# A change to a kernel

A Trainium2 kernel in Tile for eight cores. Each change is traced through the code before it is run; then its result is given, and at the end why.

## The inputs

From the reference program:

~~~python
kernel_name = 'mk_metaformer_d1_conv_nhwc768_r4_41262d'
~~~

The reference program's inputs, by name, type and shape, before any split over the cores:

~~~text
x: bfloat16 [4, 32, 32, 192]
L0_conv_Wq: bfloat16 [192, 192]
L0_conv_bq: bfloat16 [192]
L0_conv_Wk: bfloat16 [192, 192]
L0_conv_bk: bfloat16 [192]
L0_conv_Wv: bfloat16 [192, 192]
L0_conv_bv: bfloat16 [192]
L0_conv_Wp: bfloat16 [192, 192]
L0_conv_bp: bfloat16 [192]
L0_conv_rel_h: bfloat16 [63, 16]
L0_conv_rel_w: bfloat16 [63, 16]
L0_ffn_w1: bfloat16 [768, 192]
L0_ffn_b1: bfloat16 [768]
L0_ffn_alpha_w1: bfloat16 [768]
L0_ffn_alpha_a1: bfloat16 [192]
L0_ffn_w2: bfloat16 [192, 768]
L0_ffn_b2: bfloat16 [192]
L0_ffn_alpha_w2: bfloat16 [192]
L0_ffn_alpha_a2: bfloat16 [768]
~~~

## The kernel

This version passes the check below.

~~~python
import concourse.bass as bass
from concourse import mybir
F32 = mybir.dt.float32
BF = mybir.dt.bfloat16
I8 = mybir.dt.int8
I32 = mybir.dt.int32
ACT = mybir.ActivationFunctionType
OP = mybir.AluOpType
AX = mybir.AxisListType
ET = mybir.EngineType
def input_shard_spec():
    return {"x": (("core_a", "core_b"), None, None, None)}
def win(ap, dims):
    return bass.AP(ap.tensor, ap.offset, [list(ap.ap[0])] + [list(d) for d in dims])
def kernel(tc, ins, outs):
    nc = tc.nc
    pe, dve, act, pool = nc.tensor, nc.vector, nc.scalar, nc.gpsimd
    from contextlib import ExitStack
    with ExitStack() as es:
        sb = es.enter_context(tc.tile_pool(name="sb", bufs=1))
        wk = es.enter_context(tc.tile_pool(name="wk", bufs=2))
        pp = es.enter_context(tc.tile_pool(name="pp", bufs=8))
        psM = es.enter_context(tc.tile_pool(name="psM", bufs=1, space=bass.MemoryType.PSUM))
        Mb = psM.tile([128, 512], F32, name="Mb")
        Ob = psM.tile([128, 512], F32, name="Ob")
        def M_view(rows, dt, *dims):
            n = 1
            for d in dims:
                n *= d
            v = Mb[0:rows, :] if dt == F32 else Mb[0:rows, :].bitcast(dt)
            names = "abc"[:len(dims)]
            return v[:, 0:n].rearrange(f"p ({' '.join(names)}) -> p {' '.join(names)}", **dict(zip(names, dims)))
        es.enter_context(tc.manual_schedule(engines={ET.PE, ET.Activation, ET.DVE}))
        xin = ins["x"].rearrange("b h w c -> (b h w) c")
        x = sb.tile([128, 8, 192], BF, name="x")
        xv = xin.rearrange("(p j) c -> p j c", j=8)
        nc.sync.dma_start(out=x[:, 0:4, :], in_=xv[:, 0:4, :])
        nc.scalar.dma_start(out=x[:, 4:8, :], in_=xv[:, 4:8, :])
        act.preload_act_table_set("natural_log_exp_and_others")
        def cload(name, shape, src, eng=nc.sync):
            t = sb.tile(shape, BF, name=name)
            eng.dma_start(out=t[:], in_=src)
            return t
        wq_s = cload("wq_s", [96, 2, 192], ins["L0_conv_Wq"].rearrange("(k p) n -> p k n", p=96))
        rel_s = sb.tile([63, 2, 16], BF, name="rel_s")
        nc.sync.dma_start(out=rel_s[:, 0, :], in_=ins["L0_conv_rel_w"][:, :])
        nc.sync.dma_start(out=rel_s[:, 1, :], in_=ins["L0_conv_rel_h"][:, :])
        wk_s = cload("wk_s", [96, 2, 192], ins["L0_conv_Wk"].rearrange("(k p) n -> p k n", p=96))
        ppid = nc.tensor.partition_id()
        phalf = pe.snap((ppid % 2) * 512)
        poff = pe.snap(16 - (ppid % 2) * 16)
        warm = sb.tile([128, 512], BF, name="warm")
        dve.memset(warm[:].bitcast(I32), 0)
        wqp = sb.tile([128, 2, 12, 32], BF, name="wqp")
        wkp = sb.tile([128, 2, 12, 32], BF, name="wkp")
        wv = sb.tile([128, 2, 192], BF, name="wv")
        dve.memset(wqp[:].bitcast(I32), 0)
        nc.sync.dma_start(out=wqp[112:113, 1, :, 0:16], in_=ins["L0_conv_bq"].rearrange("(o h c) -> o h c", o=1, c=16))
        dve.memset(wv[96:128, 1, :].bitcast(I32), 0)
        nc.sync.dma_start(out=wv[0:96], in_=ins["L0_conv_Wv"].rearrange("(k p) n -> p k n", p=96))
        nc.sync.dma_start(out=wv[112:113, 1, :], in_=ins["L0_conv_bv"][None, :])
        io = sb.tile([128, 128], I32, name="io")
        pool.iota(io[:], [[1, 128]], base=128, channel_multiplier=-1)
        ioj = sb.tile([63, 63], I32, name="ioj")
        pool.iota(ioj[:], [[1, 63]], base=0, channel_multiplier=1)
        pool.memset(wkp[:].bitcast(I32), 0)
        rhw = sb.tile([63, 2, 4, 128], BF, name="rhw")
        pool.memset(rhw[:].bitcast(I32), 0)
        xnT = sb.tile([128, 2, 1024], BF, name="xnT")
        ident = sb.tile([128, 128], BF, name="ident")
        dve.tensor_single_scalar(ident[:], io[:], 128.0, OP.is_equal)
        j62 = sb.tile([63, 63], BF, name="j62")
        dve.tensor_single_scalar(j62[:], ioj[:], 62.0, OP.is_equal)
        io2 = sb.tile([128, 128], I32, name="io2")
        dve.tensor_single_scalar(io2[:], io[:], 31, OP.bitwise_and)
        i32t = sb.tile([128, 128], BF, name="i32t")
        dve.tensor_single_scalar(i32t[:], io2[:], 0.0, OP.is_equal)
        wbh = sb.tile([128, 32, 4, 32], BF, name="wbh")
        idv = ident[:].rearrange("p (h c) -> p h c", c=32)[:, :, 0:16].unsqueeze(1).to_broadcast([128, 16, 4, 16])
        dve.tensor_copy(wbh[:, 0:16, :, 0:16], idv)
        e112 = sb.tile([128, 1], F32, name="e112")
        dve.tensor_copy(e112[:], ident[:, 112:113])
        xc = xnT[96:128, 1, :].rearrange("p (r a w) -> p r a w", r=2, a=16)
        idk = ident[96:128, 96:112]
        eps6 = sb.tile([128, 1], F32, name="eps6")
        dve.memset(eps6[:], 1e-6)
        eps5 = sb.tile([128, 1], F32, name="eps5")
        dve.memset(eps5[:], 1e-5)
        spid = nc.sync.partition_id()
        shalf = spid % 2
        xo = sb.tile([128, 2, 2, 192], BF, name="xo")
        nc.sync.dma_start(out=xo[:], in_=xin[bass.ds(shalf * 512, 512), :].rearrange("(c p j) n -> p c j n", c=2, j=2))
        w1 = cload("w1", [128, 6, 192], ins["L0_ffn_w1"].rearrange("(p k) c -> p k c", k=6))
        w2 = cload("w2", [96, 2, 768], ins["L0_ffn_w2"].rearrange("(p k) n -> p k n", k=2))
        aw1 = cload("aw1", [128, 6], ins["L0_ffn_alpha_w1"].rearrange("(p k) -> p k", k=6))
        b1 = cload("b1", [128, 6], ins["L0_ffn_b1"].rearrange("(p k) -> p k", k=6))
        aw2 = cload("aw2", [96, 2], ins["L0_ffn_alpha_w2"].rearrange("(p k) -> p k", k=2))
        def bload(name, n):
            return cload(name, [128, n], ins[name][None, :].to_broadcast([128, n]))
        wp = sb.tile([128, 3, 192], BF, name="wp")
        pool.memset(wp[:].bitcast(I32), 0)
        for h in range(4):
            nc.sync.dma_start(out=wp[32 * h:32 * h + 16, :, :],
                              in_=ins["L0_conv_Wp"].rearrange("(g h c) n -> h c g n", h=4, c=16)[h])
        bp = bload("L0_conv_bp", 192)
        b2 = bload("L0_ffn_b2", 192)
        aw2b = bload("L0_ffn_alpha_w2", 192)
        aa1 = bload("L0_ffn_alpha_a1", 192)
        aa2 = bload("L0_ffn_alpha_a2", 768)
        psP = tc.tile_pool(name="psP", bufs=1, space=bass.MemoryType.PSUM)
        pP = psP.__enter__()
        def P_tile(i, shape=(128, 512), dt=F32):
            return pP.tile(list(shape), dt, name=f"P{i}", tag=f"P{i}")
        def warmup(n, w=512):
            for i in range(n):
                pe.matmul(Ob[:, 0:w], lhsT=warm[:, 0:128], rhs=warm[:, 0:w], start=True, stop=True)
        warmup(10)
        for h in range(4):
            pool.tensor_copy(rhw[:, :, h, 32 * h:32 * h + 16], rel_s[:])
        pool.tensor_copy(wqp[0:96, :, :, 0:16], wq_s[:].rearrange("p k (h c) -> p k h c", c=16))
        pool.tensor_copy(wkp[0:96, :, :, 0:16], wk_s[:].rearrange("p k (h c) -> p k h c", c=16))
        pool.tensor_scalar(wkp[96:128, 1, :, 16:32], idk.unsqueeze(1).to_broadcast([32, 12, 16]), 4.0, None, OP.mult)
        pool.tensor_copy(wbh[:, 16:32, :, 0:16], idv)
        trw = sb.tile([128, 4, 64], BF, name="trw")
        trh = sb.tile([128, 4, 48], BF, name="trh")
        wbw = sb.tile([128, 32, 128], BF, name="wbw")
        def rel_tables():
            tt = P_tile(4)
            tw = tt[:, 0:256].rearrange("p (h a) -> p h a", a=64)
            th = tt[:, 256:448].rearrange("p (h a) -> p h a", a=48)
            for h in range(4):
                pe.matmul(tw[:, h, 0:63], lhsT=rhw[:, 0, h, :], rhs=j62[:], start=True, stop=True)
            for h in range(4):
                pe.matmul(th[:, h, 0:47], lhsT=rhw[:, 1, h, :], rhs=j62[:, bass.ds(poff, 47)], start=True, stop=True)
            act.copy(trh[:, :, 0:47], th[:, :, 0:47])
            act.copy(trw[:, :, 0:63], tw[:, :, 0:63])
            for h in range(4):
                pool.tensor_copy(wbh[:, :, h, 16:32], win(trh[:, h, 0:1], [[1, 32], [1, 16]]))
        def rel_windows(h):
            dve.tensor_copy(wbw[:, :, 32 * h:32 * h + 32], win(trw[:, h, 0:1], [[1, 32], [1, 32]]))
        def ln_tiles(n, name):
            return (sb.tile([128, n, 6], F32, name="st" + name), sb.tile([128, n, 2], F32, name="mv" + name),
                    sb.tile([128, 3, n], F32, name="rn" + name))
        def ln_stats(L, src, js):
            for j in js:
                dve.bn_stats(L[0][:, j, :], src(j))
            for j in js:
                dve.bn_aggr(L[1][:, j, :], L[0][:, j:j + 1, :])
        def ln_rstd(L, eps):
            act.activation(L[2][:, 0], L[1][:, :, 1], ACT.Ln, bias=eps[:])
            act.activation(L[2][:, 1], L[2][:, 0], ACT.Exp, scale=-0.5)
        def ln_shift(L, extra=None):
            rs, nb = L[2][:, 1], L[2][:, 2]
            if extra is not None:
                dve.tensor_scalar(rs, rs, extra, None, OP.mult)
            dve.scalar_tensor_tensor(nb, L[1][:, :, 0], -1.0, rs, OP.mult, OP.mult)
            return rs, nb
        xn = sb.tile([128, 8, 192], BF, name="xn")
        xnTv = xnT[0:96].rearrange("c k (p j) -> c k j p", j=8)
        LA = [ln_tiles(4, f"a{q}") for q in range(2)]
        def norm_x(q, jj, eng):
            rs, nb = LA[q][2][:, 1], LA[q][2][:, 2]
            j = 4 * q + jj
            if eng is act:
                act.activation(xn[:, j, :], x[:, j, :], ACT.Identity, bias=nb[:, jj:jj + 1], scale=rs[:, jj:jj + 1])
            else:
                dve.tensor_scalar(xn[:, j, :], x[:, j, :], rs[:, jj:jj + 1], nb[:, jj:jj + 1], OP.mult, OP.add)
        def transpose_x(tp, q, jj):
            for k in range(2):
                pe.transpose(tp[k][:, jj, :], xn[:, 4 * q + jj, 96 * k:96 * k + 96], ident[:])
        ln_stats(LA[0], lambda j: x[:, j, :], range(4))
        dve.tensor_scalar(xc, idk.unsqueeze(1).unsqueeze(3).to_broadcast([32, 2, 16, 32]), e112[96:128, :], None, OP.add)
        ln_rstd(LA[0], eps6)
        rel_tables()
        ln_stats(LA[1], lambda j: x[:, 4 + j, :], range(2))
        ln_shift(LA[0])
        tp0 = [P_tile(i, (96, 4, 128), BF) for i in (0, 1)]
        tp1 = [P_tile(i, (96, 4, 128), BF) for i in (2, 3)]
        norm_x(0, 3, act)
        for jj in range(2):
            norm_x(0, jj, dve)
        ln_stats(LA[1], lambda j: x[:, 4 + j, :], range(2, 4))
        ln_rstd(LA[1], eps6)
        norm_x(0, 2, dve)
        ln_shift(LA[1])
        norm_x(1, 3, act)
        for jj in range(4):
            transpose_x(tp0, 0, jj)
            warmup(1)
        for jj in range(3):
            norm_x(1, jj, dve)
        act.copy(xnTv[:, 0, 0:4, :], tp0[0][:])
        rel_windows(0)
        for jj in range(4):
            transpose_x(tp1, 1, jj)
            warmup(1)
        dve.tensor_copy(xnTv[:, 1, 0:4, :], tp0[1][:])
        act.copy(xnTv[:, 0, 4:8, :], tp1[0][:])
        dve.tensor_copy(xnTv[:, 1, 4:8, :], tp1[1][:])
        rel_windows(1)
        rel_windows(2)
        KA = (96, 113)
        qg = sb.tile([128, 3, 512], BF, name="qg")
        kg = sb.tile([128, 3, 1024], BF, name="kg")
        vp = sb.tile([128, 8, 12, 32], BF, name="vp")
        qh = [sb.tile([128, 3, 512], BF, name=f"qh{i}") for i in range(2)]
        qw = sb.tile([128, 3, 512], BF, name="qw")
        pool.memset(vp[:, :, :, 16:32], 1.0)
        qga = qg[:].rearrange("p g (a w) -> p g a w", w=32)
        qwa = qw[:].rearrange("p g (a w) -> p g w a", w=32)
        def mm_q(ps, g):
            for k in range(2):
                pe.matmul(ps, lhsT=wqp[0:KA[k], k, 4 * g:4 * g + 4, :],
                          rhs=xnT[0:KA[k], k, bass.ds(phalf, 512)], start=k == 0, stop=k == 1)
        def mm_k(ps, g, i):
            for k in range(2):
                pe.matmul(ps, lhsT=wkp[0:KA[k], k, 4 * g:4 * g + 4, :], rhs=xnT[0:KA[k], k, 512 * i:512 * i + 512],
                          start=k == 0, stop=k == 1)
        def mm_h(ps, g, i):
            v = ps[:, :].rearrange("p (a w) -> p a w", w=32)
            for a in range(16):
                pe.matmul(v[:, a, :], lhsT=wbh[:, 16 * i + 15 - a, :, :], rhs=qga[:, g, a, :], start=True, stop=True)
        def mm_w(ps, g):
            v = ps[:, :].rearrange("p (w a) -> p w a", a=16)
            for w in range(32):
                pe.matmul(v[:, w, :], lhsT=wbw[:, 31 - w, :], rhs=qga[:, g, :, w], start=True, stop=True)
        def mm_v(ps, b):
            for i in range(2):
                for k in range(2):
                    pe.matmul(ps[:, 192 * i:192 * i + 192], lhsT=xnT[0:KA[k], k, 128 * (b + i):128 * (b + i) + 128],
                              rhs=wv[0:KA[k], k, :], start=k == 0, stop=k == 1)
        def out_w(g, ps):
            dve.tensor_copy(qwa[:, g], ps[:, :].rearrange("p (w a) -> p w a", a=16))
        def out_v(b, ps):
            dve.tensor_copy(vp[:, b:b + 2, :, 0:16], ps[:, 0:384].rearrange("p (b h c) -> p b h c", b=2, c=16))
        q0, k0, k1, h0, h1, w0 = (P_tile(i) for i in range(6))
        mm_q(q0[:], 0)
        mm_k(k0[:], 0, 0)
        dve.tensor_copy(qg[:, 0], q0[:])
        act.mul(kg[:, 0, 0:512], k0[:], 0.25)
        mm_v(Mb, 0)
        mm_v(Ob, 2)
        mm_h(h0[:], 0, 0)
        rel_windows(3)
        mm_w(w0[:], 0)
        act.copy(qh[0][:, 0], h0[:])
        out_w(0, w0[:])
        mm_k(k1[:], 0, 1)
        mm_h(h1[:], 0, 1)
        act.mul(kg[:, 0, 512:1024], k1[:], 0.25)
        out_v(0, Mb)
        out_v(2, Ob)
        dve.tensor_copy(qh[1][:, 0], h1[:])
        psP.__exit__(None, None, None)
        psS = es.enter_context(tc.tile_pool(name="psS", bufs=2, space=bass.MemoryType.PSUM, reuse_waits="tile"))
        def S_tile(shape=(128, 3, 512), dt=F32):
            return psS.tile(list(shape), dt, name="S", tag="S")
        def job_q(g):
            mm_q(Mb[:, :], g)
            dve.tensor_copy(qg[:, g], Mb[:, :])
        def job_k(g, i):
            mm_k(Mb[:, :], g, i)
            dve.tensor_scalar(kg[:, g, 512 * i:512 * i + 512], Mb[:, :], 0.25, None, OP.mult)
        def job_h(g, i):
            mm_h(Mb, g, i)
            dve.tensor_copy(qh[i][:, g], Mb[:, :])
        def job_w(g):
            mm_w(Mb, g)
            out_w(g, Mb)
        def job_v(b):
            mm_v(Mb, b)
            out_v(b, Mb)
        W = {}
        def prep_scalars():
            a1 = sb.tile([128, 4], F32, name="a1")
            dve.tensor_reduce(a1[:, 0:1], aa1[:], AX.X, OP.add)
            dve.tensor_reduce(a1[:, 1:2], aa2[:], AX.X, OP.add)
            dve.tensor_scalar(a1[:, 0:1], a1[:, 0:1], 1.0 / 192, None, OP.mult)
            dve.tensor_scalar(a1[:, 1:2], a1[:, 1:2], 1.0 / 768, None, OP.mult)
            dve.reciprocal(a1[:, 2:4], a1[:, 0:2])
            a1m, a2m, W["ia1"], W["ia2"] = (a1[:, i:i + 1] for i in range(4))
            W["s1"] = sb.tile([128, 6], F32, name="s1")
            dve.tensor_scalar(W["s1"][:], aw1[:], a1m, None, OP.mult)
            W["b1"] = sb.tile([128, 6], F32, name="b1f")
            dve.tensor_copy(W["b1"][:], b1[:])
            W["gam"] = sb.tile([128, 192], F32, name="gam")
            dve.tensor_scalar(W["gam"][:], aw2b[:], a2m, None, OP.mult)
            lim = sb.tile([128, 4], F32, name="lim")
            dve.tensor_scalar(lim[:, 0:1], W["ia2"], 10.0, None, OP.mult)
            dve.tensor_scalar(lim[:, 1:2], W["ia2"], -10.0, None, OP.mult)
            dve.tensor_tensor(lim[:, 2:3], lim[:, 0:1], lim[:, 1:2], OP.max)
            dve.tensor_tensor(lim[:, 3:4], lim[:, 0:1], lim[:, 1:2], OP.min)
            dve.tensor_scalar(lim[:, 0:1], lim[:, 2:3], 7.0, None, OP.min)
            W["hi"] = lim[:, 0:1]
            lo8 = sb.tile([128, 1], I8, name="lo8")
            dve.tensor_scalar(lo8[:], lim[:, 3:4], -8.0, None, OP.max)
            dve.tensor_copy(lim[:, 1:2], lo8[:])
            W["lo"] = lim[:, 1:2]
            W["iaw1"] = sb.tile([128, 6], F32, name="iaw1")
            dve.reciprocal(W["iaw1"][:], aw1[:])
            W["iaw2"] = sb.tile([96, 2], F32, name="iaw2")
            dve.reciprocal(W["iaw2"][:], aw2[:])
            W["xr"] = sb.tile([128, 2, 2, 192], F32, name="xr")
            pool.tensor_tensor(W["xr"][:], xo[:], bp[:].unsqueeze(1).unsqueeze(1).to_broadcast([128, 2, 2, 192]), OP.add)
        w18 = sb.tile([128, 6, 192], I8, name="w18")
        wq1 = sb.tile([128, 6, 192], BF, name="wq1")
        w28 = sb.tile([96, 2, 768], I8, name="w28")
        wq2 = sb.tile([96, 2, 768], BF, name="wq2")
        wq1T = sb.tile([96, 2, 6, 128], BF, name="wq1T")
        wq2T = sb.tile([128, 6, 192], BF, name="wq2T")
        wq2v = wq2[:].rearrange("p c (h k) -> p c k h", k=6)
        wq2Tv = wq2T[:].rearrange("p k (d c) -> p c k d", c=2)
        def prep_w1(i):
            for k in (3 * i, 3 * i + 1, 3 * i + 2):
                dve.tensor_scalar(w18[:, k], w1[:, k], W["iaw1"][:, k:k + 1], None, OP.mult)
            dve.tensor_scalar(wq1[:, 3 * i:3 * i + 3], w18[:, 3 * i:3 * i + 3], 7.0, -8.0, OP.min, OP.max)
        def prep_w2(c):
            dve.tensor_scalar(w28[:, c], w2[:, c], W["iaw2"][:, c:c + 1], None, OP.mult)
            dve.tensor_scalar(wq2[:, c], w28[:, c], 7.0, -8.0, OP.min, OP.max)
        def job_w1t(c):
            m = M_view(96, BF, 6, 128)
            for k in range(6):
                pe.transpose(m[:, k, :], wq1[:, k, 96 * c:96 * c + 96], ident[:])
            dve.tensor_copy(wq1T[:, c], m)
        def job_w2t(c):
            m = M_view(128, BF, 6, 96)
            for k in range(6):
                pe.transpose(m[:, k, :], wq2v[:, c, k, :], ident[0:96, 0:96])
            dve.tensor_copy(wq2Tv[:, c], m)
        on = sb.tile([128, 3, 512], BF, name="on")
        onv = on[:].rearrange("p g (c t j) -> p g c j t", c=2, j=2)
        t_ = sb.tile([128, 2, 2, 192], F32, name="t_")
        tb = sb.tile([128, 2, 2, 192], F32, name="tb")
        xq8 = sb.tile([128, 2, 2, 192], I8, name="xq8")
        xq = sb.tile([128, 2, 2, 192], BF, name="xq")
        xqT = sb.tile([96, 2, 2, 256], BF, name="xqT")
        hq = sb.tile([128, 2, 6, 256], BF, name="hq")
        yo = sb.tile([128, 2, 2, 192], BF, name="yo")
        yf = sb.tile([128, 2, 2, 192], F32, name="yf")
        LB = [ln_tiles(2, f"b{c}") for c in range(2)]
        def tail_proj(c):
            m = M_view(128, F32, 2, 192)
            for j in range(2):
                for g in range(3):
                    pe.matmul(m[:, j], lhsT=onv[:, g, c, j, :], rhs=wp[:, g, :], start=g == 0, stop=g == 2)
            for j in range(2):
                dve.tensor_tensor(t_[:, c, j], m[:, j], W["xr"][:, c, j], OP.add)
            pool.tensor_tensor(tb[:, c], t_[:, c], b2[:].unsqueeze(1).to_broadcast([128, 2, 192]), OP.add)
            ln_stats(LB[c], lambda j: t_[:, c, j, :], range(2))
        def tail_rstd(c):
            ln_rstd(LB[c], eps5)
        def tail_quant(c):
            rs, nb = ln_shift(LB[c], W["ia1"])
            for j in range(2):
                dve.tensor_scalar(xq8[:, c, j], t_[:, c, j], rs[:, j:j + 1], nb[:, j:j + 1], OP.mult, OP.add)
                dve.tensor_scalar(xq[:, c, j], xq8[:, c, j], 7.0, -8.0, OP.min, OP.max)
        def tail_xqT(c):
            m = M_view(96, BF, 2, 2, 128)
            for j in range(2):
                for k in range(2):
                    pe.transpose(m[:, k, j, :], xq[:, c, j, 96 * k:96 * k + 96], ident[:])
            dve.tensor_copy(xqT[:, c].rearrange("p k (j t) -> p k j t", j=2), m)
        def tail_ffn1(c):
            s = S_tile([128, 6, 256])
            for k in range(6):
                for i in range(2):
                    pe.matmul(s[:, k, :], lhsT=wq1T[:, i, k, :], rhs=xqT[:, c, i], start=i == 0, stop=i == 1)
            act.preload_act_table_set("gelu_and_others")
            for k in range(6):
                gl = wk.tile([128, 256], F32, name="gl")
                act.activation(gl[:], s[:, k, :], ACT.Gelu, bias=W["b1"][:, k:k + 1], scale=W["s1"][:, k:k + 1])
                g8 = wk.tile([128, 256], I8, name="g8")
                dve.tensor_scalar(g8[:], gl[:], W["ia2"], W["hi"], OP.mult, OP.min)
                dve.tensor_scalar(hq[:, c, k], g8[:], W["lo"], None, OP.max)
            if c == 0:
                act.preload_act_table_set("natural_log_exp_and_others")
        def tail_ffn2(c):
            m = M_view(128, F32, 2, 192)
            for k in range(6):
                for j in range(2):
                    pe.matmul(m[:, j], lhsT=hq[:, c, k, 128 * j:128 * j + 128], rhs=wq2T[:, k, :],
                              start=k == 0 and j == 0, stop=k == 5 and j == 1)
            for j in range(2):
                dve.tensor_tensor(yf[:, c, j], m[:, j], W["gam"][:], OP.mult)
                dve.tensor_tensor(yo[:, c, j], yf[:, c, j], tb[:, c, j], OP.add)
        every = [sb.tile([128, 8, 384], BF, name=f"every{c}") for c in range(2)]
        ov = outs[0].rearrange("b h w c -> (b h w c)").rearrange("(r c p f) -> c p r f", r=8, c=2, p=128)
        def tail_gather(c):
            with tc.collective(replica_groups=[list(range(8))], shared_outs=[every[c][:]], sems=1) as cc:
                (recv,) = cc.sems
                cc.remote_dma_broadcast_einops(every[c][:], yo[:, c].rearrange("p j c -> p (j c)"), remote_sem=recv,
                                               repeat="R p f -> S p R f")
                cc.wait_inc(recv, 16, acquire=[every[c][:]])
            if c == 0:
                nc.sync.dma_start(out=ov[c], in_=every[c][:])
            else:
                nc.sync.dma_start(out=ov[c, :, 0:4], in_=every[c][:, 0:4])
                nc.scalar.dma_start(out=ov[c, :, 4:8], in_=every[c][:, 4:8])
        seq = [(c, g, b2_, h) for c in range(2) for g in range(3) for b2_ in range(4) for h in range(4)]
        tiles = [seq[3 * i:3 * i + 3] for i in range(32)]
        quads = [(c, g, b2_) for c in range(2) for g in range(3) for b2_ in range(4)]
        P = {}
        def scores(t):
            s = S_tile()
            def each():
                for sub in range(2):
                    for i, (c, g, bb, h) in enumerate(tiles[t]):
                        yield (s[:, i, 256 * sub:256 * sub + 256], slice(32 * h, 32 * h + 32), g, 2 * bb + sub,
                               slice(256 * c, 256 * c + 256), sub)
            for o, r, g, b, q, sub in each():
                pe.matmul(o, lhsT=kg[r, g, 128 * b:128 * b + 128], rhs=qh[b // 4][r, g, q], start=sub == 0, stop=False)
            for o, r, g, b, q, sub in each():
                pe.matmul(o, lhsT=i32t[r, :], rhs=qw[r, g, q], start=False, stop=sub == 1)
            p = pp.tile([128, 3, 512], BF, name="P", tag="P")
            act.activation(p[:], s[:], ACT.Exp)
            for i, job in enumerate(tiles[t]):
                P[job] = p[:, i, :]
        def av(quad):
            c, g, bb = quad
            for sub in range(2):
                for h in range(4):
                    pe.matmul(Ob[32 * h:32 * h + 32, 0:256], lhsT=vp[:, 2 * bb + sub, 4 * g + h, :],
                              rhs=P[c, g, bb, h][:, 256 * sub:256 * sub + 256],
                              start=bb == 0 and sub == 0, stop=bb == 3 and sub == 1)
            if bb == 3:
                normalise(c, g)
        def normalise(c, g):
            l = wk.tile([128, 256], F32, name="l")
            r = wk.tile([128, 256], F32, name="r")
            o = on[:, g, 256 * c:256 * c + 256]
            if (c, g) != (1, 2):
                ob = wk.tile([128, 256], F32, name="ob")
                dve.tensor_copy(ob[:], Ob[:, 0:256])
                dve.stream_shuffle(l[:], ob[:], [16] * 32)
                dve.reciprocal(r[:], l[:])
                dve.tensor_tensor(o, ob[:], r[:], OP.mult)
            else:
                dve.stream_shuffle(l[:], Ob[:, 0:256], [16] * 32)
                act.activation(r[:], l[:], ACT.Ln)
                act.activation(r[:], r[:], ACT.Exp, scale=-1.0)
                dve.tensor_tensor(o, Ob[:, 0:256], r[:], OP.mult)
        plan = {
            0: [(job_q, 1)], 1: [(job_v, 4)], 2: [(job_k, 1, 0)], 3: [(job_w, 1)], 4: [(job_h, 1, 0)],
            5: [(job_k, 1, 1)], 6: [(job_v, 6), (job_q, 2)], 7: [(job_h, 1, 1)], 8: [(job_k, 2, 0), (job_w, 2)],
            9: [(job_h, 2, 0)], 10: [(prep_scalars,)],
            11: [(job_k, 2, 1), (prep_w1, 0)], 12: [(job_h, 2, 1), (prep_w1, 1)],
            14: [(job_w1t, 0), (prep_w2, 0)], 16: [(job_w1t, 1), (prep_w2, 1)],
            18: [(job_w2t, 0)], 20: [(job_w2t, 1)],
            21: [(tail_proj, 0)], 23: [(tail_rstd, 0), (tail_quant, 0)], 25: [(tail_xqT, 0)], 26: [(tail_ffn1, 0)],
            30: [(tail_ffn2, 0), (tail_gather, 0)],
        }
        nq = 0
        for t in range(32):
            scores(t)
            if t % 2 == 1:
                while nq < 24 and 4 * nq + 3 < 3 * (t - 1):
                    av(quads[nq])
                    nq += 1
                    if nq % 4 == 0:
                        break
            for f, *a in plan.get(t, ()):
                f(*a)
        while nq < 24:
            av(quads[nq])
            nq += 1
        tail_proj(1)
        tail_rstd(1)
        tail_quant(1)
        tail_xqT(1)
        tail_ffn1(1)
        tail_ffn2(1)
        tail_gather(1)
~~~

## The check

Each version is built for the chip and then run in the instruction-level simulator with its race detector on. The run must end, and the outputs must be finite and agree with the reference within bounds. A version can fail by a data race, a semaphore race, a deadlock, NaN or inf, wrong values, a read of memory that it has not written, or a refusal by the build. The simulator fills memory that was never written with NaN and refuses most reads of bytes that still belong to an earlier tile. Tile gives a tile its slot at its first write; tiles of one tag take their slots in the order in which the code first writes them, while other ready work may be reordered; a deadlock over slots is found when the kernel is built. The race detector takes semaphore waits and drains, with what follows from them, as order. Queue order serves between TensorE's matmuls and transposes, except in the row-tile case below; on another engine it does not order a compute instruction's write after an earlier compute instruction's read, whatever the distance. It also counts as data races, when nothing orders them, two engines on one PSUM bank and 32-partition quadrant, reads included; two matmuls from different row tiles of one tiling mode into one bank and quadrant; and two Pool instructions in which different Q7 cores both read or both write the same 16 partitions, the cores being counted from each operand's start partition. A wait on an engine's compute instruction covers its earlier compute instructions. Most reads of SBUF or PSUM bytes last written under another tensor's name are refused, padding included.

## Change 1, to the kernel above

~~~diff
--- before.py
+++ after.py
@@ -114,9 +114,14 @@
         def warmup(n, w=512):
             for i in range(n):
                 pe.matmul(Ob[:, 0:w], lhsT=warm[:, 0:128], rhs=warm[:, 0:w], start=True, stop=True)
+        def warmup2(n):
+            d = P_tile(4)
+            for i in range(n):
+                pe.matmul(d[:], lhsT=warm[:, 0:128], rhs=warm[:], start=True, stop=True)
         warmup(10)
         for h in range(4):
             pool.tensor_copy(rhw[:, :, h, 32 * h:32 * h + 16], rel_s[:])
+        pool.tensor_scalar(xc, idk.unsqueeze(1).unsqueeze(3).to_broadcast([32, 2, 16, 32]), e112[96:128, :], None, OP.add)
         pool.tensor_copy(wqp[0:96, :, :, 0:16], wq_s[:].rearrange("p k (h c) -> p k h c", c=16))
         pool.tensor_copy(wkp[0:96, :, :, 0:16], wk_s[:].rearrange("p k (h c) -> p k h c", c=16))
         pool.tensor_scalar(wkp[96:128, 1, :, 16:32], idk.unsqueeze(1).to_broadcast([32, 12, 16]), 4.0, None, OP.mult)
@@ -169,7 +174,6 @@
             for k in range(2):
                 pe.transpose(tp[k][:, jj, :], xn[:, 4 * q + jj, 96 * k:96 * k + 96], ident[:])
         ln_stats(LA[0], lambda j: x[:, j, :], range(4))
-        dve.tensor_scalar(xc, idk.unsqueeze(1).unsqueeze(3).to_broadcast([32, 2, 16, 32]), e112[96:128, :], None, OP.add)
         ln_rstd(LA[0], eps6)
         rel_tables()
         ln_stats(LA[1], lambda j: x[:, 4 + j, :], range(2))
@@ -184,21 +188,21 @@
         norm_x(0, 2, dve)
         ln_shift(LA[1])
         norm_x(1, 3, act)
+        warmup(2)
         for jj in range(4):
             transpose_x(tp0, 0, jj)
-            warmup(1)
+        warmup(2)
         for jj in range(3):
             norm_x(1, jj, dve)
         act.copy(xnTv[:, 0, 0:4, :], tp0[0][:])
-        rel_windows(0)
         for jj in range(4):
             transpose_x(tp1, 1, jj)
-            warmup(1)
+        warmup(4)
         dve.tensor_copy(xnTv[:, 1, 0:4, :], tp0[1][:])
         act.copy(xnTv[:, 0, 4:8, :], tp1[0][:])
         dve.tensor_copy(xnTv[:, 1, 4:8, :], tp1[1][:])
+        rel_windows(0)
         rel_windows(1)
-        rel_windows(2)
         KA = (96, 113)
         qg = sb.tile([128, 3, 512], BF, name="qg")
         kg = sb.tile([128, 3, 1024], BF, name="kg")
@@ -233,24 +237,24 @@
             dve.tensor_copy(qwa[:, g], ps[:, :].rearrange("p (w a) -> p w a", a=16))
         def out_v(b, ps):
             dve.tensor_copy(vp[:, b:b + 2, :, 0:16], ps[:, 0:384].rearrange("p (b h c) -> p b h c", b=2, c=16))
-        q0, k0, k1, h0, h1, w0 = (P_tile(i) for i in range(6))
+        q0, k0, k1, h0, w0 = (P_tile(i) for i in (0, 1, 2, 3, 5))
         mm_q(q0[:], 0)
+        dve.tensor_copy(qg[:, 0], q0[:])
         mm_k(k0[:], 0, 0)
-        dve.tensor_copy(qg[:, 0], q0[:])
         act.mul(kg[:, 0, 0:512], k0[:], 0.25)
+        rel_windows(2)
+        rel_windows(3)
         mm_v(Mb, 0)
+        mm_h(h0[:], 0, 0)
+        act.copy(qh[0][:, 0], h0[:])
+        mm_w(w0[:], 0)
+        out_w(0, w0[:])
         mm_v(Ob, 2)
-        mm_h(h0[:], 0, 0)
-        rel_windows(3)
-        mm_w(w0[:], 0)
-        act.copy(qh[0][:, 0], h0[:])
-        out_w(0, w0[:])
         mm_k(k1[:], 0, 1)
-        mm_h(h1[:], 0, 1)
         act.mul(kg[:, 0, 512:1024], k1[:], 0.25)
+        warmup2(2)
         out_v(0, Mb)
         out_v(2, Ob)
-        dve.tensor_copy(qh[1][:, 0], h1[:])
         psP.__exit__(None, None, None)
         psS = es.enter_context(tc.tile_pool(name="psS", bufs=2, space=bass.MemoryType.PSUM, reuse_waits="tile"))
         def S_tile(shape=(128, 3, 512), dt=F32):
@@ -271,6 +275,7 @@
             mm_v(Mb, b)
             out_v(b, Mb)
         W = {}
+        lazy = []
         def prep_scalars():
             a1 = sb.tile([128, 4], F32, name="a1")
             dve.tensor_reduce(a1[:, 0:1], aa1[:], AX.X, OP.add)
@@ -312,11 +317,12 @@
         wq2Tv = wq2T[:].rearrange("p k (d c) -> p c k d", c=2)
         def prep_w1(i):
             for k in (3 * i, 3 * i + 1, 3 * i + 2):
-                dve.tensor_scalar(w18[:, k], w1[:, k], W["iaw1"][:, k:k + 1], None, OP.mult)
-            dve.tensor_scalar(wq1[:, 3 * i:3 * i + 3], w18[:, 3 * i:3 * i + 3], 7.0, -8.0, OP.min, OP.max)
+                lazy.append(lambda k=k: dve.tensor_scalar(w18[:, k], w1[:, k], W["iaw1"][:, k:k + 1], None, OP.mult))
+            js = slice(3 * i, 3 * i + 3)
+            lazy.append(lambda: dve.tensor_scalar(wq1[:, js], w18[:, js], 7.0, -8.0, OP.min, OP.max))
         def prep_w2(c):
-            dve.tensor_scalar(w28[:, c], w2[:, c], W["iaw2"][:, c:c + 1], None, OP.mult)
-            dve.tensor_scalar(wq2[:, c], w28[:, c], 7.0, -8.0, OP.min, OP.max)
+            lazy.append(lambda: dve.tensor_scalar(w28[:, c], w2[:, c], W["iaw2"][:, c:c + 1], None, OP.mult))
+            lazy.append(lambda: dve.tensor_scalar(wq2[:, c], w28[:, c], 7.0, -8.0, OP.min, OP.max))
         def job_w1t(c):
             m = M_view(96, BF, 6, 128)
             for k in range(6):
@@ -407,6 +413,8 @@
                     for i, (c, g, bb, h) in enumerate(tiles[t]):
                         yield (s[:, i, 256 * sub:256 * sub + 256], slice(32 * h, 32 * h + 32), g, 2 * bb + sub,
                                slice(256 * c, 256 * c + 256), sub)
+            if fill.get(t, 0):
+                pe.matmul(s[:, 0, 0:fill[t]], lhsT=warm[:, 0:128], rhs=warm[:, 0:fill[t]], start=True, stop=True)
             for o, r, g, b, q, sub in each():
                 pe.matmul(o, lhsT=kg[r, g, 128 * b:128 * b + 128], rhs=qh[b // 4][r, g, q], start=sub == 0, stop=False)
             for o, r, g, b, q, sub in each():
@@ -431,16 +439,17 @@
             if (c, g) != (1, 2):
                 ob = wk.tile([128, 256], F32, name="ob")
                 dve.tensor_copy(ob[:], Ob[:, 0:256])
-                dve.stream_shuffle(l[:], ob[:], [16] * 32)
-                dve.reciprocal(r[:], l[:])
-                dve.tensor_tensor(o, ob[:], r[:], OP.mult)
+                lazy.append(lambda: dve.stream_shuffle(l[:], ob[:], [16] * 32))
+                for i in range(0, 256, 64):
+                    lazy.append(lambda i=i: dve.reciprocal(r[:, i:i + 64], l[:, i:i + 64]))
+                lazy.append(lambda: dve.tensor_tensor(o, ob[:], r[:], OP.mult))
             else:
                 dve.stream_shuffle(l[:], Ob[:, 0:256], [16] * 32)
                 act.activation(r[:], l[:], ACT.Ln)
                 act.activation(r[:], r[:], ACT.Exp, scale=-1.0)
                 dve.tensor_tensor(o, Ob[:, 0:256], r[:], OP.mult)
         plan = {
-            0: [(job_q, 1)], 1: [(job_v, 4)], 2: [(job_k, 1, 0)], 3: [(job_w, 1)], 4: [(job_h, 1, 0)],
+            0: [(job_h, 0, 1)], 1: [(job_q, 1)], 2: [(job_k, 1, 0), (job_v, 4)], 3: [(job_w, 1)], 4: [(job_h, 1, 0)],
             5: [(job_k, 1, 1)], 6: [(job_v, 6), (job_q, 2)], 7: [(job_h, 1, 1)], 8: [(job_k, 2, 0), (job_w, 2)],
             9: [(job_h, 2, 0)], 10: [(prep_scalars,)],
             11: [(job_k, 2, 1), (prep_w1, 0)], 12: [(job_h, 2, 1), (prep_w1, 1)],
@@ -449,6 +458,7 @@
             21: [(tail_proj, 0)], 23: [(tail_rstd, 0), (tail_quant, 0)], 25: [(tail_xqT, 0)], 26: [(tail_ffn1, 0)],
             30: [(tail_ffn2, 0), (tail_gather, 0)],
         }
+        fill = {t: 256 for t in range(32)}
         nq = 0
         for t in range(32):
             scores(t)
@@ -460,6 +470,11 @@
                         break
             for f, *a in plan.get(t, ()):
                 f(*a)
+            for _ in range(2):
+                if lazy:
+                    lazy.pop(0)()
+        while lazy:
+            lazy.pop(0)()
         while nq < 24:
             av(quads[nq])
             nq += 1
~~~

### Trace

1. Hunks in diff order:
   - `warmup2` adds matmuls into tag P4 of the psP pool.
   - The `xc` write (xnT partitions 96..127, k=1) moves from DVE to Pool and earlier.
   - The `warmup` calls on Ob are regrouped.
   - `rel_windows` moves. `h1` goes from the prologue, and q0/k0/k1/h0/w0 take P0, P1, P2, P3 and P5. The mm and copy order changes.
   - `lazy = []` is added. `prep_w1` and `prep_w2` now append closures.
   - `scores` gets a filler matmul into `s[:, 0, 0:256]`.
   - `normalise` defers its shuffle, reciprocal (four pieces) and multiply.
   - The plan changes at t=0, 1 and 2. `fill` is 256 for all t.
   - Two closures are popped per t after the plan, and the rest after the loop.

2. `xc` on Pool: `pool.tensor_scalar(xc, idk..., e112[96:128, :], ...)`. `ident` and `e112` are written by DVE earlier in the code. All operands are in SBUF and start at partition 96, so the Trainium skill's ban on PSUM for GpSimd is not touched. The later DVE/ACT copies write xnT partitions 0..95, which are disjoint. The readers `xnT[0:113]` come afterwards. Closed by the position of the line.

3. `warmup2`: does `P_tile(4)` collide with `tt` of `rel_tables`? P4 has one slot. The last readers of `tt` are `act.copy(trh...)` and `act.copy(trw...)`, traced much earlier, and `h1` no longer uses the tag. The slot can be released, so there is no cycle. `d` is never read.

4. Prologue order: `rel_windows(0..3)` all precede `mm_w(w0[:], 0)`, which reads all 128 columns of `wbw`. `dve.tensor_copy(qg[:, 0], q0[:])` precedes `mm_h` and `mm_w`. `mm_v(Ob, 2)` is followed by `out_v(2, Ob)`, with no warmup on Ob between them. `out_v(0, Mb)` precedes the next Mb use, `job_h(0, 1)` at t=0. Closed.

5. Does `qh[1][:, 0]` arrive in time? `job_h(0,1)` runs after scores(0). `qh[1]` is first read where bb=2, job 8, which lies in tiles[2]. Closed. For g=1, job 16 is in tiles[5]; job_q(1) at 1, job_k(1,0) at 2, job_w(1) at 3 and job_h(1,0) at 4 come before it. `job_v(4)` at t=2 writes vp blocks 4 and 5, first read by quad 2 at t=5. Closed.

6. Filler: `s[:, 0, 0:256]` is 256 fp32 columns in one bank with start=True on all 128 rows. The first score matmul into that bank has start=True at sub 0, which clears the bits over the bank and overwrites columns 0:256. At sub 1 the bits of columns 256:512 are clear, so it overwrites. Values are therefore safe. The filler uses all rows and the scores use a 32-row tile: is that a row-tile race? The check names two row tiles of one tiling mode, and these are two modes. The printed lines do not settle how the full-array write is ordered with the row tile, so a small doubt stays open.

7. Closure binding in `lazy`: `k=k` and `i=i` are bound. `js`, `c`, `l`, `r`, `o` and `ob` are locals of each call and are not rebound. Closed.

8. When do the closures run? First the `av` schedule. The condition is `4 * nq + 3 < 3 * (t - 1)` at odd t, with a break at each multiple of four:
   - t=3 gives nq=1, t=5 gives 3, t=7 gives 4 with normalise(0,0).
   - t=9 gives 6, t=11 gives 7, t=13 gives 8 with normalise(0,1).
   - t=15 gives 10, t=17 gives 12 with normalise(0,2).
   
   Each such normalise appends 6 closures: one shuffle, four reciprocals, one multiply. The six of t=7 are popped at t=7, 8 and 9, so the queue is empty at t=10.

9. Does `prep_w1` finish before `job_w1t(0)` at t=14? Each `prep_w1` appends 4 closures, three for w18 and one for wq1:
   - t=11: e1..e4 are appended; e1, e2 are popped.
   - t=12: e5..e8 are appended; e3, e4 are popped, so wq1[:, 0:3] is now written.
   - t=13: normalise(0,1) appends N1..N6; e5, e6 are popped.
   - t=14: the plan runs before the pop. The queue still begins with e7 (`w18[:, 5]`) and e8 (`wq1[:, 3:6]`).
   
   `job_w1t(0)` loops `for k in range(6)` and issues `pe.transpose(m[:, k, :], wq1[:, k, 96 * c:...], ident[:])`. For k=3, 4 and 5 it reads columns no instruction has written. e8 is traced only after it, so Tile records it as a write after that read, not as its producer. No later wait can repair this. `wq1` is a bufs=1 tile of sb with no other writer, so those bytes hold the fill. This is a read of never-written memory.

10. `prep_w2(0)` at t=14 appends A1, A2 behind N1..N6. Pops: t=14 e7, e8; t=15 N1, N2; t=16 N3, N4 (B1, B2 appended); t=17 N5, N6 (M1..M6 of normalise(0,2) appended). At t=18 `job_w2t(0)` runs before the pop of A1, A2, so `wq2[:, 0]` is read before any write to `wq2` at all; A2 is that tile's first write. A second read of unwritten memory, possibly found already at build because the tile has no slot at that point.

11. The attention output: pops are t=18 A1, A2; t=19 B1, B2; t=20 M1, M2. At t=21 `tail_proj(0)` reads `onv[:, g, 0, j, :]` for g=2, and M6, the multiply that writes `on[:, 2, 0:256]`, is still queued. A third read before the write.

12. Slots of `l`, `r` and `ob`: N6 is popped at t=17 and M1 at t=20, so instances do not interleave, and the queue is drained before the final normalise(1,2). No slot cycle is seen there.

13. Weighing: steps 9, 10 and 11 are certain on every schedule, because trace order fixes producer and consumer. The first in program order is the transpose of `wq1[:, 3:6]` at t=14; the `wq2` read may be refused sooner, but it is the same kind. NaN spreading from the fill would be a consequence of these reads. The filler doubt of step 6 ranks far below. The forecast is failure by a read of memory never written.

Verdict before the run: it reads memory that it has not written, or goes out of bounds (chance of passing: 3 in 100).

### Result

The version produced NaN or inf.

~~~text
concourse.bass_interp.WorkerFailure: Worker process crashed during simulation: 1 (exit code 1), 2 (exit code 1), 3 (exit code 1), 4 (exit code 1), 5 (exit code 1), 6 (exit code 1), 7 (exit code 1), 8 (exit code 1)
Worker 1 raised bass_rust.NonfiniteError: Mb_106 has 36864 nan elements, 50%
(The other workers' errors are in this exception's `raised`, and on stderr.)
~~~

## Trying a fix

Step 9: the view of `Mb_106` holds 96 × 6 × 128 = 73728 bf16 elements; the transposes k=3, 4, 5 fill 96 × 3 × 128 = 36864 with NaN, the reported 50%. Draining `lazy` before its consumers also mends steps 10 and 11 and keeps the deferral.

~~~diff
--- before.py
+++ after.py
@@ -277,4 +277,7 @@
         W = {}
         lazy = []
+        def flush():
+            while lazy:
+                lazy.pop(0)()
         def prep_scalars():
             a1 = sb.tile([128, 4], F32, name="a1")
@@ -325,4 +328,5 @@
             lazy.append(lambda: dve.tensor_scalar(wq2[:, c], w28[:, c], 7.0, -8.0, OP.min, OP.max))
         def job_w1t(c):
+            flush()
             m = M_view(96, BF, 6, 128)
             for k in range(6):
@@ -330,4 +334,5 @@
             dve.tensor_copy(wq1T[:, c], m)
         def job_w2t(c):
+            flush()
             m = M_view(128, BF, 6, 96)
             for k in range(6):
@@ -346,4 +351,5 @@
         LB = [ln_tiles(2, f"b{c}") for c in range(2)]
         def tail_proj(c):
+            flush()
             m = M_view(128, F32, 2, 192)
             for j in range(2):
~~~

The drain at t=14 issues e7, e8 and N1..N6 before the transposes. `prep_w2` is then popped by t=16, and the drain at t=18 writes `on` for g=2 before `tail_proj(0)`. Queue order is kept, so the slots of `l`, `r` and `ob` turn over as before, and no storage is added. What remains is a fault hidden by the NaN: the filler beside the row tiles, or `xc` on Pool cores counted from partition 96. Chance of passing: 82 in 100.

The patched version passed the check.

The pass confirms that the unissued closures were the fault; the patched version was not run on a chip. The patch cures it: the producers are issued before the transposes. The drain at t=14 gives up the spreading of N1..N6. With this plan it suffices: the drain at t=18 only brings M3..M6 forward, and the one in `tail_proj` finds an empty queue. Both are guards, and no run tested them alone.

## Why change 1 failed

The rule comes from the code: a closure in `lazy` issues nothing until it is popped, and the loop runs `plan` before its two pops, so a consumer in the plan sees only what earlier pops have issued. Before the change `prep_w1`, `prep_w2` and `normalise` issued their instructions at once, which put every producer ahead of its reader.

On a chip (not run) the fault harms too: the late write is ordered after the read, so half of `wq1T[:, 0]` would hold leftover SBUF bytes, and `tail_ffn1` uses them as weights.

The trace in hindsight. The trace was right about the cause, though the message reports the unwritten bytes as NaN, not as a refused read. Step 9 decided it.

Step 12 is false in "instances do not interleave": `dve.tensor_copy(ob[:], Ob[:, 0:256])` of normalise(0,2) is issued at once at t=17, before N5 and N6 are popped, and N6 still reads the older `ob`. The two slots of `wk` cover this. In the patched version N1..N6 are already issued at t=14.

Step 10's guess "possibly found already at build" is settled: the build went through. Step 6's filler and the `xc` write on Pool are untouched by the repair and pass the simulator, which settles nothing about the chip.

To carry over. When a change defers instructions into a queue drained a few per iteration, count the pops up to each consumer, including whether the plan runs before the pop, and check that every producer has been issued before its reader.
